# A change to a kernel

A Trainium2 kernel in raw Bass. Each change is traced through the code before it is run; then its result is given, and at the end why.

## The inputs

The reference program's inputs, by name, type and shape:

~~~text
x: float32 [16, 128, 128]
cond_1024: float32 [16, 128]
L0_cond_Wx: float32 [128, 512]
L0_cond_Wh: float32 [128, 512]
L0_cond_b: float32 [512]
L0_attn_W_theta: float32 [32, 128]
L0_attn_W_phi: float32 [32, 128]
L0_attn_W_g: float32 [128, 128]
L0_cond2_Wx: float32 [128, 512]
L0_cond2_Wh: float32 [128, 512]
L0_cond2_b: float32 [512]
L0_ffn_W1: float32 [128, 512]
L0_ffn_b1: float32 [512]
L0_ffn_W2: float32 [512, 128]
L0_ffn_b2: float32 [128]
~~~

## The kernel

This version passes the check below. Parts that the changes do not touch are left out, as marked.

~~~python
import math
from contextlib import ExitStack
import concourse.bass as bass
from concourse import mybir
def build(nc, x, cond, l1_wx, l1_wh, l1_b, w_theta, w_phi, w_g,
          l2_wx, l2_wh, l2_b, f_w1, f_b1, f_w2, f_b2, out):
    f32 = mybir.dt.float32
    bf16 = mybir.dt.bfloat16
    f16 = mybir.dt.float16
    ALU = mybir.AluOpType
    ACT = mybir.ActivationFunctionType
    NB, T, D = x.shape
    H = D
    LAT = w_theta.shape[0]
    P = 128
    CH = P // NB
    NCH = T // CH
# ... lines 18 to 25 stand in the diff
    Z_UNIT = 2.0 ** 10
    W_LOW, W_HIGH = 2.0 ** 8, 2.0 ** 18
    i32 = mybir.dt.int32
    EXPONENT = 0x7F800000
    ctx = ExitStack()
    with ctx:
        def sb(name, shape, dt=f32):
            return ctx.enter_context(nc.sbuf_tensor(name, shape, dt))
        def ps(name):
            return ctx.enter_context(nc.psum_tensor(name, [P, 512], f32))
        def sem(name):
            return ctx.enter_context(nc.semaphore(name))
        x_rows = sb("x_rows", [P, 2, D])
        xT = sb("xT", [P, NCH + 1, P])
        x2T = sb("x2T", [P, NCH + 1, P])
        xin = sb("xin", [P, 2, P])
        xres = sb("xres", [P, 2, P])
        ident = sb("ident", [P, P])
# ... lines 44 to 50 stand in the diff
        w_quarters = sb("w_quarters", [P, 4])
        w_diag = sb("w_diag", [P, P])
# ... lines 53 to 55 left out
        units = sb("units", [P, 2])
        exponent = sb("exponent", [P, 1], i32)
# ... lines 58 to 64 stand in the diff
        wtp = sb("wtp", [P, 2, D])
        wg_rows = sb("wg_rows", [P, D])
# ... lines 67 to 72 left out
        ogate = sb("ogate", [P, NB])
# ... lines 74 to 79 left out
        ring = sb("ring", [P, STEPS, NB])
# ... lines 81 to 93 left out
        fbank = [ps("fbank0"), ps("fbank1")]
        gbank, ibank, cell = ps("gbank"), ps("ibank"), ps("cell")
        bankU, bankV, bankY = ps("bankU"), ps("bankV"), ps("bankY")
        c_scan, tanhc = cell[:, 0:2 * NB], cell[:, 2 * NB:3 * NB]
# ... lines 98 to 102 left out
        def shared_cols(p, g):
            if g == GO:
                return bankV[:, (2 + p) * P:(3 + p) * P]
            return (gbank if g == GG else ibank)[:, p * P:(p + 1) * P]
        ident_ready = sem("ident_ready")
        weights2_loaded = sem("weights2_loaded")
        cond_loaded = sem("cond_loaded")
        rows_loaded = [sem("rows_loaded0"), sem("rows_loaded1")]
        x_transposed = sem("x_transposed")
# ... lines 112 to 125 stand in the diff
        f_ready = [sem("f_ready1"), sem("f_ready2")]
        g_ready = [sem("g_ready1"), sem("g_ready2")]
        i_ready = [sem("i_ready1"), sem("i_ready2")]
        o_ready = [sem("o_ready1"), sem("o_ready2")]
        f_done = [sem("f_done1"), sem("f_done2")]
        scan_inputs = [sem("scan_inputs1"), sem("scan_inputs2")]
        h_inputs = [sem("h_inputs1"), sem("h_inputs2")]
        scale_made = [sem("scale_made1"), sem("scale_made2")]
# ... lines 134 to 137 left out
        high_ready = sem("high_ready")
        o_done = [sem("o_done1"), sem("o_done2")]
        c_ready = [sem("c_ready1"), sem("c_ready2")]
        h_ready = [sem("h_ready1"), sem("h_ready2")]
        hi_ready = [sem("hi_ready1"), sem("hi_ready2")]
# ... lines 143 to 150 stand in the diff
        outer_ready = sem("outer_ready")
        p_kept = sem("p_kept")
# ... lines 153 to 173 left out
        def gate_cols(g):
            return slice(g * H, (g + 1) * H)
        x_ctb = x.rearrange("b (c t) d -> c t b d", t=CH)
        out_tb = out.rearrange("b (c t) d -> c t b d", t=CH)
        def h_unit(layer):
            return scale[layer][:, 0:1]
        def w_unit(layer):
            return scale[layer][:, 1:2]
        def h_back(layer):
            return scale[layer][:, 2:3]
        def pair_back(layer):
# ... lines 185 to 205 stand in the diff
            def move_rows(c, slot):
                sp.wait_ge(rows_kept, c + 3 + (c == NCH - 1))
                sp.dma_start(rows_t[c * CH:(c + 1) * CH, :, :], rows[:, slot, :]).then_inc(rows_moved[slot], 16)
            for c in range(NCH):
# ... lines 210 to 233 left out
            with sp.Fori(1, ITER) as i:
# ... lines 235 to 241 left out
                sp.wait_ge(y_copied, c2 + 3)
                sp.dma_start(out_tb[bass.ds(c2, 1)].rearrange("o t b d -> (o t) b d"), y_sb[:, 0, :]
                             ).then_inc(y_stored[0], 16)
            store(NCH - 1, 1, NCH + 1)
            for slot in range(2):
# ... lines 247 to 253 stand in the diff
                                    pattern=[[-1, P]], channel_multiplier=1).then_inc(ident_ready, 1)
            nc.gpsimd.memset(wtp[:], 0.0).then_inc(wtp_cleared, 1)
            pool.wait_ge(wtp_cleared, 1)
# ... lines 257 to 267 stand in the diff
                           allow_slow_non_contiguous=True).then_inc(weights2_loaded, 16)
            pool.dma_start(b2[:], f_b2.unsqueeze(0).broadcast_to([P, D])).then_inc(weights2_loaded, 16)
            nc.gpsimd.memset(x2T[:, NCH, :], 0.0).then_inc(set2_ready, 1)
        UP_BANKS = [bankU, gbank, fbank[0], cell]
        @block.tensor
        def _(pe):
            def gate_out(p, g):
# ... lines 275 to 286 stand in the diff
                for k in range(n):
                    nc.tensor.matmul(fbank[k % 2][:, :], warm_w[:], warm_four, start=True, stop=True)
            def fill(p, n):
# ... lines 290 to 302 stand in the diff
                        pe.wait_ge(seeded, after_seeds[g])
                    for part in parts:
                        last = nc.tensor.matmul(step_out(p, t, g), wh_parts[layer][:, part, gate_cols(g)],
                                                h[:, (s - 1) % STEPS, :],
                                                start=False, stop=True, skip_group_check=True)
                    return last
                pe.wait_ge(h_ready[layer], count)
                nc.tensor.matmul(step_out(p, t, GF), whf[layer][:], ring[:, (s - 1) % STEPS, :],
                                 start=False, stop=True, skip_group_check=True).then_inc(f_ready[layer], 1)
                pe.wait_ge(hi_ready[layer], count)
                passes(h_hi, GG, (0, 1))
                passes(h_hi, GI, (0,))
                pe.wait_ge(lo_ready[layer], count)
# ... lines 316 to 358 stand in the diff
                                 ).then_inc(proj_ready, 1)
            def row_products(half, bank):
                nc.tensor.matmul(bank[:, 0:2 * D], ring[:, CH * half:CH * half + CH, :].rearrange("p t b -> p (t b)"),
# ... lines 362 to 370 left out
            def beside1(i, s, first=False, last=False):
                p, t = s // CH, s % CH
                if t == 0:
                    pe.wait_ge(rows_loaded[1 - p], i * 16 + 16 * (p + 1))
# ... lines 375 to 392 stand in the diff
                    if first:
                        pe.wait_ge(hist_cleared, 1)
                    nc.tensor.matmul(bankU[:, 0:2 * P], proj_at[:], first_two, start=True, stop=True
                                     ).then_inc(queries_ready, 1)
                if t == 4 and not no_history:
                    pe.wait_ge(queries_kept, i * 2 + (p + 1))
                    pe.wait_ge(rows_kept, i * 2 + (p + 2))
                    score_products(0, ring[:, CH * (1 - p):CH * (2 - p), :].rearrange("p t b -> p (t b)"), 0, 2 * P
                                   ).then_inc(scores_ready, 1)
# ... lines 402 to 432 stand in the diff
                    early_attention(rows[:, p, D:2 * D], 0, 0, 2 * P)
# ... lines 434 to 447 stand in the diff
                beside1(0, s, first=True)
            with pe.Fori(1, ITER - 1) as i:
# ... lines 450 to 462 left out
            nc.tensor.matmul(fbank[1][:, 0:D], last_keys, proj[:, 0, :], start=True, stop=True).then_inc(rows_ready, 1)
            fill(1, 1)
# ... lines 465 to 472 stand in the diff
            project_gate(1, 0, GI, x2T[:, 0, :]).then_inc(i_ready[1], 1)
# ... lines 474 to 480 stand in the diff
                for k in range(2):
                    last = nc.tensor.matmul(bankU[:, P * k:P * k + P],
# ... lines 483 to 485 left out
            LATE = T - STEPS
            def attend_pair(q):
# ... lines 488 to 490 left out
                for k in range(2):
                    last = nc.tensor.matmul(bankY[:, LATE * k:LATE * k + LATE],
# ... lines 493 to 504 left out
            for s in range(STEPS):
                if s > 0:
                    step(1, s, s, x2_read=2 if s == 2 else None,
                         after_seeds={2: {GG: 3 * NCH + 1, GI: 3 * NCH + 2}, 3: {GO: 3 * NCH + 3},
# ... lines 509 to 521 left out
                if s == 2:
                    pe.wait_ge(rows_moved[1], 16 * (ITER + 1))
                    pe.wait_ge(rows_moved[0], 16 * (ITER + 2))
# ... lines 525 to 530 stand in the diff
                if s in (10, 11, 12):
                    if s == 10:
                        pe.wait_ge(p_kept, NB // 2)
                    for j in ((0,), (1,), (2, 3))[s - 10]:
                        last = ffn_up(0, j)
# ... lines 536 to 544 stand in the diff
                        pe.wait_ge(o_done[1], s + 1)
                        last = project_gate(1, 1, g, x2T[:, 1, :])
                    if s == 3:
                        last.then_inc(x2_projected, 1)
# ... lines 549 to 567 left out
            with pe.Fori(1, ITER) as i:
                for s in range(STEPS):
                    p, t = s // CH, s % CH
                    c = i * 2 + p
                    step(1, s, i * STEPS + s,
                         after_seeds={SEEDED[t - 1]: c * 3 + (3 * NCH + t)} if t in (1, 2, 3) else {})
# ... lines 574 to 577 left out
                    if t == 1:
                        for j in range(2, 4):
                            last = ffn_up(1 - p, j)
# ... lines 581 to 593 left out
                    if t == 6:
                        fill(p, FILL2[t])
                        pe.wait_ge(relu_done, c * 4 + 4)
                        ffn_down(3).then_inc(y_ready, 1)
# ... lines 598 to 604 stand in the diff
                    if t in (3, 6, 7):
                        pe.wait_ge(seeded, c * 3 + (3 * NCH + {3: 1, 6: 2, 7: 3}[t]))
                        pe.wait_ge(o_done[1], i * STEPS + (s + 1))
                        last = project_gate(1, 1 - p, {3: GG, 6: GI, 7: GO}[t], xin[:, 1 - p, :])
# ... lines 609 to 618 left out
            for j in range(NJ):
# ... lines 620 to 623 left out
                last = ffn_down(j)
            last.then_inc(y_ready, 1)
        @block.scalar
        def _(act):
            act.dma_start(wh[0][:], l1_wh).then_inc(wh1_loaded, 16)
            act.dma_start(wx[0][:], l1_wx).then_inc(wx1_loaded, 16)
            act.wait_ge(consts_ready, 1)
            nc.scalar.activation(warm[:], warm_w[:, 0:1], ACT.Sigmoid)
            act.wait_ge(cond_transposed, 1)
# ... lines 633 to 643 stand in the diff
                if k == 2:
# ... lines 645 to 651 stand in the diff
                if s == 12:
                    act.wait_ge(scale_made[1], SCALED + 4)
                    nc.scalar.mul(wh_parts[1][:, 0, :], wh[1][:], w_unit(1)).then_inc(parts_ready[1], 1)
                if s == 13:
                    nc.scalar.mul(wh_rest[:], wh[1][:], w_unit(1)).then_inc(parts_ready[1], 1)
# ... lines 657 to 664 stand in the diff
                    act.sem_inc(f_done[layer], 1)
# ... lines 666 to 707 stand in the diff
                    nc.scalar.mul(xT[:, bass.ds(c, 1), :].rearrange("p c n -> p (c n)"),
                                  bankU[:, 0:P], Z_UNIT).then_inc(xT_kept, 1)
                if first and s == 7:
                    nc.scalar.copy(same_batch[:].rearrange("p (c n) -> p c n", c=2),
                                   bankY[:, 3 * P:4 * P].unsqueeze(1).broadcast_to([P, 2, P])).then_inc(rows_kept, 1)
                if t == 2 and not (first and p == 0):
                    keep_rows(p, i, i * 2 + p)
                if first and s == 3:
                    act.sem_inc(queries_kept, 1)
# ... lines 717 to 731 stand in the diff
                    step(0, s, i * STEPS + s)
# ... lines 733 to 750 stand in the diff
                    nc.scalar.copy(p_batch[:, 2 * q:2 * q + 2, :].rearrange("p a n -> p (a n)"),
                                   bankU[:, 0:2 * D]).then_inc(p_kept, 1)
            with act.Fori(1, ITER) as i:
# ... lines 754 to 760 stand in the diff
                                     bias=b1[:, j:j + 1]).then_inc(relu_act_done, 1)
# ... lines 762 to 770 stand in the diff
            nc.vector.memset(exponent[:], EXPONENT).then_inc(units_set, 1)
            dve.wait_ge(ident_ready, 2)
            nc.vector.tensor_copy(batch_of[:].rearrange("p (t b) -> p t b", b=NB),
                                  ident[0:NB, 0:NB].unsqueeze(1).broadcast_to([NB, CH, NB])).then_inc(batch_ready, 1)
# ... lines 775 to 783 left out
            def top_of(layer, top):
                dve.wait_ge(top_ready[layer], 1)
                nc.vector.tensor_reduce(w_top[:], top, axis=mybir.AxisListType.X, op=ALU.max
                                        ).then_inc(scale_made[layer], 1)
            def power_of(layer, made):
                dve.wait_ge(scale_made[layer], made)
                nc.vector.tensor_tensor(out=w_pow[:].bitcast(i32), in0=w_top[:].bitcast(i32), in1=exponent[:],
                                        op=ALU.bitwise_and).then_inc(scale_made[layer], 1)
                dve.wait_ge(scale_made[layer], made + 1)
                nc.vector.tensor_scalar(w_pow[:], w_pow[:], W_LOW, W_HIGH, ALU.max, ALU.min
                                        ).then_inc(scale_made[layer], 1)
            def inverse_of(layer, made):
                dve.wait_ge(scale_made[layer], made)
                nc.vector.tensor_tensor(out=w_inv[:].bitcast(i32), in0=w_pow[:].bitcast(i32), in1=exponent[:],
                                        op=ALU.bitwise_xor).then_inc(scale_made[layer], 1)
            def units_of(layer, made):
                nc.vector.tensor_scalar(scale[layer][:, 0:1], w_pow[:], 2.0 ** 5 / W_LOW, None,
                                        ALU.mult).then_inc(scale_made[layer], 1)
# ... lines 802 to 841 stand in the diff
                                        op=ALU.mult).then_inc(hi_ready[layer], 1)
# ... lines 843 to 850 stand in the diff
            def early_x2(c):
                dve.wait_ge(early_attn_ready, c + 1)
                nc.vector.scalar_tensor_tensor(out=x2T[:, c, :], in0=xT[:, c, :], scalar=1.0 / Z_UNIT,
                                               in1=bankV[:, P * c:P * c + P], op0=ALU.mult, op1=ALU.add
                                               ).then_inc(x2_first, 1)
            def beside1(i, s):
                p, t = s // CH, s % CH
                if t == 5 and isinstance(i, int) and p == 0:
                    dve.sem_inc(scores_kept, 1)
                elif t == 5:
                    dve.wait_ge(scores_ready, i * 2 + (p + 1))
                    keep_scores(2 * P)
                if t == CH - 1 and (p == 0 or isinstance(i, int)):
                    if isinstance(i, int):
                        keep_first(p)
                    else:
                        keep_late(0, i * STEPS - CH)
# ... lines 868 to 873 stand in the diff
                nc.vector.tensor_copy(hist_late[:, :, bass.ds(at_col, CH)].rearrange("p b t -> p t b"),
                                      ring[:, CH * p:CH * p + CH, :]).then_inc(hist_done, 1)
            def rest_of_second(cols):
                dve.wait_ge(parts_ready[1], 2)
# ... lines 878 to 884 stand in the diff
                if s == 6:
                    dve.wait_ge(scale_made[1], 4)
                    nc.vector.tensor_reduce(w_most[1][:], w_quarters[:], axis=mybir.AxisListType.X, op=ALU.max
                                            ).then_inc(scale_made[1], 1)
# ... lines 889 to 891 left out
                if s == 8:
                    power_of(1, 7)
                if s == 9:
                    inverse_of(1, 9)
# ... lines 896 to 902 stand in the diff
                    rest_of_second(slice(2 * H, 4 * H))
            with dve.Fori(1, ITER) as i:
# ... lines 905 to 987 left out
~~~

## The check

Each version is built for the chip and then run in the instruction-level simulator with its race detector on. The run must end, and the outputs must be finite and agree with the reference within bounds. A version can fail by a data race, a semaphore race, a deadlock, NaN or inf, wrong values, a read of memory that it has not written, or a refusal by the build. The simulator fills memory that was never written with NaN and refuses most reads of bytes that still belong to an earlier tile. The race detector takes semaphore waits and drains, with what follows from them, as order. Queue order serves between TensorE's matmuls and transposes, except in the row-tile case below; on another engine it does not order a compute instruction's write after an earlier compute instruction's read, whatever the distance. It also counts as data races, when nothing orders them, two engines on one PSUM bank and 32-partition quadrant, reads included; two matmuls from different row tiles of one tiling mode into one bank and quadrant; and two Pool instructions in which different Q7 cores both read or both write the same 16 partitions, the cores being counted from each operand's start partition. A wait on an engine's compute instruction covers its earlier compute instructions. Most reads of SBUF or PSUM bytes last written under another tensor's name are refused, padding included.

## Change 1, to the kernel above

~~~diff
--- before.py
+++ after.py
@@ -18,8 +18,8 @@
     ITER = NCH // 2
     STEPS = 2 * CH
     NJ = f_w1.shape[1] // P
-    FILL1 = [0, 4, 1, 2, 1, 4, 2, 4]
-    FILL2 = [2, 2, 1, 2, 2, 3, 2, 3]
+    FILL1 = [1, 4, 1, 2, 1, 4, 2, 4]
+    FILL2 = [2, 2, 2, 2, 2, 3, 2, 3]
     GI, GF, GO, GG = range(4)
     SEEDED = [GG, GI, GO]
     SC_OUT = 1.0 / math.sqrt(D)
@@ -44,7 +44,8 @@
         ones = sb("ones", [P, P])
         wx = [sb(f"wx{n}", [P, 4 * H]) for n in (1, 2)]
         wh = [sb(f"wh{n}", [P, 4 * H]) for n in (1, 2)]
-        bias = [sb(f"bias{n}", [P, 4 * H]) for n in (1, 2)]
+        bias_rows = [sb(f"bias_rows{n}", [4, H]) for n in (1, 2)]
+        bias_cols = [sb(f"bias_cols{n}", [P, 4]) for n in (1, 2)]
         cond_rows = sb("cond_rows", [NB, H])
         h0 = sb("h0", [P, NB])
         w_most = [sb(f"w_most{n}", [P, 1]) for n in (1, 2)]
@@ -58,7 +59,8 @@
         scale = [sb(f"scale{n}", [P, 4]) for n in (1, 2)]
         unit_fill = [sb(f"unit_fill{n}", [P, NB]) for n in (1, 2)]
         ogate_h = sb("ogate_h", [P, NB])
-        seeds = [sb(f"seeds{n}", [P, 3, P]) for n in (1, 2)]
+        blank = sb("blank", [P, P])
+        h_first = sb("h_first", [P, 2, NB])
         wh_parts = [sb(f"wh_parts{n}", [P, 2, 4 * H], f16) for n in (1, 2)]
         wh_rest = sb("wh_rest", [P, 4 * H])
         whf = [sb(f"whf{n}", [P, H]) for n in (1, 2)]
@@ -112,14 +114,18 @@
         xT_kept = sem("xT_kept")
         cond_transposed = sem("cond_transposed")
         wtp_cleared = sem("wtp_cleared")
-        bias1_cleared = sem("bias1_cleared")
+        bias1_transposed = sem("bias1_transposed")
+        bias1_kept = sem("bias1_kept")
+        bias2_transposed = sem("bias2_transposed")
+        bias2_kept = sem("bias2_kept")
         attn_w_loaded = sem("attn_w_loaded")
         proj_ready = sem("proj_ready")
         consts_ready = sem("consts_ready")
         wx1_loaded = sem("wx1_loaded")
         wh1_loaded = sem("wh1_loaded")
         bias1_loaded = sem("bias1_loaded")
-        bias2_cleared = sem("bias2_cleared")
+        bias2_loaded = sem("bias2_loaded")
+        wx2_loaded = sem("wx2_loaded")
         set2_ready = sem("set2_ready")
         h0_kept = sem("h0_kept")
         rows_kept = sem("rows_kept")
@@ -143,8 +149,8 @@
         lo_ready = [sem("lo_ready1"), sem("lo_ready2")]
         parts_ready = [sem("parts_ready1"), sem("parts_ready2")]
         hist_done = sem("hist_done")
-        bias_spread = sem("bias_spread")
-        seeds2_kept = sem("seeds2_kept")
+        pool_parts = sem("pool_parts")
+        first_kept = sem("first_kept")
         seeded = sem("seeded")
         rows_ready = sem("rows_ready")
         rows_moved = [sem("rows_moved0"), sem("rows_moved1")]
@@ -185,21 +191,18 @@
             return scale[layer][:, 3:4]
         def part(layer, which, g):
             return wh_parts[layer][:, which, gate_cols(g)]
-        def rest_of_first(dve, g):
-            dve.wait_ge(high_ready, {GG: 1, GI: 2, GO: 3}[g])
-            nc.vector.scalar_tensor_tensor(out=part(0, 1, g), in0=wh[0][:, gate_cols(g)], scalar=w_unit(0),
-                                           in1=part(0, 0, g), op0=ALU.mult, op1=ALU.subtract
-                                           ).then_inc(parts_ready[0], 1)
-        PARTS = [1 + 3, 3 + 2]
+        def i_and_o(tile):
+            return tile.rearrange("p (a b n) -> p a b n", a=2, b=2)[:, :, 0, :]
+        PARTS = 3 + 2
         SCALED = 10
         SET2 = 1 + 2 + 1
         def at(eng, value):
             return value if isinstance(value, int) else eng.snap(value)
         @block.sync
         def _(sp):
+            sp.dma_start(cond_rows[:], cond).then_inc(cond_loaded, 16)
             sp.dma_start(x_rows[:, 0, :], x_ctb[0]).then_inc(rows_loaded[0], 16)
-            sp.wait_ge(bias1_cleared, 1)
-            sp.dma_start(bias[0][0:1, :], l1_b.unsqueeze(0)).then_inc(bias1_loaded, 16)
+            sp.dma_start(bias_rows[0][:], l1_b.rearrange("(g n) -> g n", g=4)).then_inc(bias1_loaded, 16)
             sp.dma_start(x_rows[:, 1, :], x_ctb[1]).then_inc(rows_loaded[1], 16)
             sp.sem_inc(rows_moved[0], 32)
             sp.sem_inc(rows_moved[1], 16)
@@ -247,7 +250,6 @@
                 sp.wait_ge(y_stored[slot], 16 * (NCH // 2 + 1 + slot))
         @block.gpsimd
         def _(pool):
-            pool.dma_start(cond_rows[:], cond).then_inc(cond_loaded, 16)
             nc.gpsimd.memset(ident[:], 0.0).then_inc(ident_ready, 1)
             pool.wait_ge(ident_ready, 1)
             nc.gpsimd.affine_select(out=ident[:], in_=ident[:], compare_op=ALU.not_equal, fill=1.0, base=0,
@@ -257,11 +259,20 @@
             pool.dma_start(wtp[0:LAT, 0, :], w_theta).then_inc(attn_w_loaded, 16)
             pool.dma_start(wtp[0:LAT, 1, :], w_phi).then_inc(attn_w_loaded, 16)
             pool.dma_start(wg_rows[:], w_g).then_inc(attn_w_loaded, 16)
-            nc.gpsimd.memset(bias[1][:], 0.0).then_inc(bias2_cleared, 1)
-            pool.wait_ge(bias2_cleared, 1)
-            pool.dma_start(bias[1][0:1, :], l2_b.unsqueeze(0)).then_inc(weights2_loaded, 16)
-            pool.dma_start(wx[1][:], l2_wx).then_inc(weights2_loaded, 16)
+            pool.dma_start(bias_rows[1][:], l2_b.rearrange("(g n) -> g n", g=4)).then_inc(bias2_loaded, 16)
             pool.dma_start(wh[1][:], l2_wh).then_inc(wh2_loaded, 16)
+            pool.dma_start(wx[1][:], l2_wx).then_inc(wx2_loaded, 16)
+            pool.wait_ge(scale_made[0], 8)
+            nc.gpsimd.tensor_scalar(i_and_o(wh_parts[0][:, 0, :]), i_and_o(wh[0][:]), w_unit(0), None,
+                                    ALU.mult).then_inc(pool_parts, 1)
+            nc.gpsimd.tensor_scalar(i_and_o(wh_rest[:]), i_and_o(wh[0][:]), w_unit(0), None,
+                                    ALU.mult).then_inc(pool_parts, 1)
+            pool.wait_ge(pool_parts, 2)
+            nc.gpsimd.tensor_tensor(out=i_and_o(wh_parts[0][:, 1, :]), in0=i_and_o(wh_rest[:]),
+                                    in1=i_and_o(wh_parts[0][:, 0, :]), op=ALU.subtract).then_inc(pool_parts, 1)
+            pool.wait_ge(h_ready[0], 2)
+            nc.gpsimd.tensor_scalar(ring[:, 0:2, :], h_first[:], h_unit(0), 1.0 / Z_UNIT, ALU.mult,
+                                    ALU.mult).then_inc(first_kept, 1)
             pool.dma_start(w1[:], f_w1).then_inc(weights2_loaded, 16)
             pool.dma_start(w2[:], f_w2.rearrange("(j p) d -> p j d", p=P)).then_inc(weights2_loaded, 16)
             pool.dma_start(b1[:], f_b1.rearrange("(j p) -> p j", p=P),
@@ -275,12 +286,9 @@
                 return fbank[p][:, 0:P] if g == GF else shared_cols(p, g)
             def step_out(p, t, g):
                 return gate_out(p, g)[:, NB * t:NB * t + NB]
-            def bias_gate(layer, p, g, start=False):
-                return nc.tensor.matmul(gate_out(p, g), bias[layer][:, gate_cols(g)], ones[:],
-                                        start=start or g == GF, stop=False, skip_group_check=True)
             def project_gate(layer, p, g, tile):
                 return nc.tensor.matmul(gate_out(p, g), wx[layer][:, gate_cols(g)], tile,
-                                        start=False, stop=False, skip_group_check=True)
+                                        start=g == GF, stop=False, skip_group_check=True)
             warm_four = warm_w[:].unsqueeze(1).broadcast_to([P, 4, P])
             warm_three = warm_w[:].unsqueeze(1).broadcast_to([P, 3, P])
             def keep_warm(n):
@@ -290,13 +298,18 @@
                 for _ in range(n):
                     nc.tensor.matmul(fbank[1 - p][:, P:4 * P], warm_w[:], warm_three, start=False, stop=True,
                                      skip_group_check=True)
-            def initial(layer, g):
-                return nc.tensor.matmul(step_out(0, 0, g), wh[layer][:, gate_cols(g)], h0[:], start=False,
+            def initial(layer, g, start=False):
+                return nc.tensor.matmul(step_out(0, 0, g), wh[layer][:, gate_cols(g)], h0[:], start=start,
                                         stop=True, skip_group_check=True)
+            def unscaled_step(s):
+                pe.wait_ge(h_ready[0], s)
+                for g, done in ((GF, f_ready), (GG, g_ready), (GI, i_ready), (GO, o_ready)):
+                    nc.tensor.matmul(step_out(0, s, g), wh[0][:, gate_cols(g)], h_first[:, s - 1, :], start=False,
+                                     stop=True, skip_group_check=True).then_inc(done[0], 1)
             def top_product(layer, out, made=2):
                 pe.wait_ge(scale_made[layer], made)
                 nc.tensor.matmul(out, ones[:], w_diag[:], start=True, stop=True).then_inc(top_ready[layer], 1)
-            def step(layer, s, count, o_parts=None, after_seeds={}, x2_read=None):
+            def step(layer, s, count, after_seeds={}, x2_read=None):
                 p, t = s // CH, s % CH
                 def passes(h, g, parts):
                     if h is h_hi and 0 in parts and g in after_seeds:
@@ -316,43 +329,42 @@
                 passes(h_lo, GG, (0, 1)).then_inc(g_ready[layer], 1)
                 passes(h_hi, GI, (1,))
                 passes(h_lo, GI, (0, 1)).then_inc(i_ready[layer], 1)
-                if o_parts:
-                    pe.wait_ge(parts_ready[layer], o_parts)
                 if x2_read:
                     pe.wait_ge(x2_first, x2_read)
                 passes(h_hi, GO, (0, 1))
                 passes(h_lo, GO, (0, 1)).then_inc(o_ready[layer], 1)
             first_two = hist[:, 0:2, :].rearrange("p c n -> p (c n)")
             pe.wait_ge(consts_ready, 1)
-            keep_warm(6)
+            keep_warm(4)
             pe.wait_ge(consts_ready, 2)
             nc.tensor.matmul(bankV[:, :], zeros[:, 0:P], warm_four, start=True, stop=True, skip_group_check=True)
+            pe.wait_ge(cond_loaded, 16)
             pe.wait_ge(ident_ready, 2)
-            pe.wait_ge(cond_loaded, 16)
             nc.tensor.transpose(bankY[:, 0:NB], cond_rows[:], ident[0:NB, 0:NB]).then_inc(cond_transposed, 1)
+            fill(0, 2)
+            pe.wait_ge(h0_kept, 1)
+            pe.wait_ge(wh1_loaded, 16)
+            initial(0, GG, start=True)
+            initial(0, GI, start=True)
+            fill(0, 1)
             pe.wait_ge(rows_loaded[0], 16)
             nc.tensor.transpose(bankU[:, 0:P], x_rows[:, 0, :], ident[:]).then_inc(x_transposed, 1)
-            top_product(0, fbank[1][:, 0:P])
             pe.wait_ge(bias1_loaded, 16)
-            bias_gate(0, 0, GG, start=True)
-            pe.wait_ge(wh1_loaded, 16)
-            pe.wait_ge(h0_kept, 1)
-            initial(0, GG)
-            bias_gate(0, 0, GI, start=True)
-            initial(0, GI)
+            nc.tensor.transpose(cell[:, P:P + 4], bias_rows[0][:], ident[0:4, 0:4]).then_inc(bias1_transposed, 1)
+            top_product(0, bankY[:, 2 * P:3 * P])
             pe.wait_ge(xT_kept, 1)
             pe.wait_ge(wx1_loaded, 16)
             project_gate(0, 0, GG, xT[:, 0, :]).then_inc(g_ready[0], 1)
             project_gate(0, 0, GI, xT[:, 0, :]).then_inc(i_ready[0], 1)
-            bias_gate(0, 0, GO)
             initial(0, GO)
             project_gate(0, 0, GO, xT[:, 0, :]).then_inc(o_ready[0], 1)
-            bias_gate(0, 0, GF)
             project_gate(0, 0, GF, xT[:, 0, :]).then_inc(f_ready[0], 1)
-            def attention_weights():
+            def attention_scores():
                 pe.wait_ge(attn_w_loaded, 48)
                 nc.tensor.matmul(bankY[:, 0:P], wtp[:, 1, :], wtp[:, 0, :], start=True, stop=True)
-                nc.tensor.matmul(bankY[:, 2 * P:3 * P], wtp[:, 0, :], wtp[:, 1, :], start=True, stop=True)
+                nc.tensor.matmul(bankY[:, 2 * P:3 * P], wtp[:, 0, :], wtp[:, 1, :], start=True, stop=True
+                                 ).then_inc(proj_ready, 1)
+            def attention_values():
                 nc.tensor.transpose(bankY[:, P:2 * P], wg_rows[:], ident[:])
                 pe.wait_ge(batch_ready, 1)
                 nc.tensor.matmul(bankY[:, 3 * P:4 * P], batch_of[:], batch_of[:], start=True, stop=True
@@ -375,18 +387,17 @@
                     nc.tensor.transpose(bankU[:, 0:P], x_rows[:, 1 - p, :], ident[:]).then_inc(x_transposed, 1)
                 no_history = first and p == 0
                 if first and s == 1:
-                    attention_weights()
+                    attention_scores()
                 if first and s == 2:
+                    attention_values()
                     pe.sem_inc(rows_ready, 1)
                     pe.sem_inc(queries_ready, 1)
                     pe.sem_inc(scores_ready, 1)
+                if first and s == CH:
+                    pe.wait_ge(first_kept, 1)
                 if t == 0 and not (first and s == 0):
                     pe.wait_ge(rows_kept, i * 2 + (p + 1))
                     row_products(1 - p, bankY)
-                if t == 0:
-                    if first and s == 0:
-                        pe.wait_ge(scale_made[0], 3)
-                    bias_gate(int(last), 1 - p, GF)
                 if t == 2:
                     pe.wait_ge(xT_kept, i * 2 + (p + 2))
                 if t == 2 and not no_history:
@@ -402,31 +413,25 @@
                 if t == 2 and not last:
                     project_gate(0, 1 - p, GF, rhs(i, p))
                 if first and s == 5:
-                    pe.wait_ge(weights2_loaded, 96)
-                    for k, g in enumerate(SEEDED):
-                        nc.tensor.matmul(bankU[:, k * P:(k + 1) * P], bias[1][:, gate_cols(g)], ones[:],
-                                         start=True, stop=True).then_inc(bias_spread, 1)
-                elif no_history:
-                    fill(0, (0, 0, 2, 2, 3, 0, 4, 3)[s])
+                    pe.wait_ge(bias2_loaded, 16)
+                    nc.tensor.transpose(bankU[:, 2 * P:2 * P + 4], bias_rows[1][:], ident[0:4, 0:4]
+                                        ).then_inc(bias2_transposed, 1)
+                if no_history:
+                    fill(0, (2, 1, 1, 2, 3, 4, 4, 3)[s])
                 else:
                     fill(p, FILL1[t])
                 if last:
                     fill(p, {2: 1, 3: 1, 4: 1}.get(t, 0))
                     due = {3: (GG,), 5: (GI,), 7: (GO,)}
-                elif no_history:
-                    due = {3: (GG,), 4: (GI,), 5: (GO,)}
                 else:
                     due = {3: (GG, GI), 4: (GO,)}
                 for g in due.get(t, ()):
-                    pe.wait_ge(seeded, t - 2 if no_history else i * 6 + (3 * p + 3))
+                    pe.wait_ge(seeded, i * 6 + (3 * p + 3))
                     pe.wait_ge(o_done[0], i * STEPS + (s + 1))
                     if last:
                         initial(1, g)
                     else:
                         project_gate(0, 1 - p, g, rhs(i, p))
-                if first and s in (0, 2, 3):
-                    pe.wait_ge(o_done[0], s + 1)
-                    bias_gate(0, 1, SEEDED[max(s - 1, 0)]).then_inc(bias_spread, 1)
                 if t == 6 and not no_history:
                     pe.wait_ge(scores_kept, i * 2 + (p + 1))
                     pe.wait_ge(o_done[0], i * STEPS + (s + 1))
@@ -434,14 +439,15 @@
             def seeds_before(c, t):
                 return {1: {GG: c * 3 + 1, GI: c * 3 + 2}, 2: {GO: c * 3 + 3}}.get(t, {})
             for s in range(STEPS):
-                if s == 1:
-                    pe.wait_ge(parts_ready[0], 3)
-                if s > 0:
-                    step(0, s, s, o_parts=PARTS[0] if s == 1 else None,
-                         after_seeds=seeds_before(1, s - CH) if s > CH else
-                         {SEEDED[s - 3]: s - 2} if 3 <= s <= 5 else {})
+                if s == 3:
+                    pe.wait_ge(parts_ready[0], 2)
+                    pe.wait_ge(pool_parts, 3)
+                if s in (1, 2):
+                    unscaled_step(s)
+                elif s > 0:
+                    step(0, s, s, after_seeds=seeds_before(1, s - CH) if s > CH else {})
                 if s == 7:
-                    pe.wait_ge(seeds2_kept, 1)
+                    pe.wait_ge(bias2_kept, 1)
                     top_product(1, bankU[:, 3 * P:4 * P], 6)
                 if s == 8:
                     pe.wait_ge(scale_made[1], 7)
@@ -465,8 +471,6 @@
             pe.wait_ge(rows_kept, NCH + 2)
             pe.wait_ge(scores_kept, NCH + 1)
             early_attention(rows[:, 0, D:2 * D], 0, 0, P).then_inc(early_attn_ready, 1)
-            pe.wait_ge(rows_kept, NCH + 3)
-            bias_gate(1, 1, GF)
             fill(1, 1)
             pe.wait_ge(x2_first, 1)
             project_gate(1, 0, GG, x2T[:, 0, :]).then_inc(g_ready[1], 1)
@@ -474,7 +478,7 @@
             project_gate(1, 0, GO, x2T[:, 0, :]).then_inc(o_ready[1], 1)
             project_gate(1, 0, GF, x2T[:, 0, :]).then_inc(f_ready[1], 1)
             pe.sem_inc(x2_projected, 1)
-            pe.wait_ge(parts_ready[1], PARTS[1])
+            pe.wait_ge(parts_ready[1], PARTS)
             def outer_pair(q):
                 if q >= 1:
                     pe.wait_ge(p_kept, q)
@@ -525,6 +529,7 @@
                 if 2 <= s < 2 + NB // 2:
                     outer_pair(s - 2)
                 if s == 2:
+                    pe.wait_ge(rows_kept, NCH + 3)
                     project_gate(1, 1, GF, x2T[:, 1, :])
                 if 4 <= s < 4 + NB // 2:
                     attend_pair(s - 4)
@@ -536,9 +541,8 @@
                     if s == 12:
                         last.then_inc(hidden_ready, 2)
                 if s == 13:
-                    bias_gate(1, 0, GF)
                     project_gate(1, 0, GF, x2T[:, 2, :])
-                fill(s // CH, {3: 1, 13: 1, 14: 1, 15: 2}.get(s, 0))
+                fill(s // CH, {3: 1, 13: 2, 14: 1, 15: 2}.get(s, 0))
                 if s in (2, 3):
                     for g in ((GG,), (GI, GO))[s - 2]:
                         pe.wait_ge(seeded, 3 * NCH + 2 * s - 3)
@@ -598,7 +602,6 @@
                     if t == 2:
                         pe.wait_ge(xin_loaded[1 - p], i * 16 + 16)
                     if t == 2:
-                        bias_gate(1, 1 - p, GF)
                         project_gate(1, 1 - p, GF, xin[:, 1 - p, :])
                     if t not in (5, 6):
                         fill(p, FILL2[t])
@@ -633,11 +636,10 @@
             nc.scalar.mul(h0[:], bankY[:, 0:NB], Z_UNIT).then_inc(h0_kept, 1)
             act.wait_ge(x_transposed, 1)
             nc.scalar.mul(xT[:, 0, :], bankU[:, 0:P], Z_UNIT).then_inc(xT_kept, 1)
-            def high_of_first(g):
-                nc.scalar.mul(part(0, 0, g), wh[0][:, gate_cols(g)], w_unit(0)).then_inc(high_ready, 1)
+            act.sem_inc(seeded, 3)
             def keep_proj(k):
                 if k == 0:
-                    act.wait_ge(proj_ready, 1)
+                    act.wait_ge(proj_ready, 2)
                     nc.scalar.mul(proj[:, 0, :], bankY[:, 0:P], pair_back(0))
                 if k == 1:
                     nc.scalar.mul(proj[:, 1, :], bankY[:, P:2 * P], h_back(0))
@@ -645,7 +647,7 @@
                     nc.scalar.mul(proj_at[:], bankY[:, 2 * P:3 * P], pair_back(0)).then_inc(rows_kept, 1)
             def set_layer2(s):
                 if s == 5:
-                    act.wait_ge(weights2_loaded, 96)
+                    act.wait_ge(wx2_loaded, 16)
                     nc.scalar.mul(wx[1][:, 0:2 * H], wx[1][:, 0:2 * H], Z_UNIT).then_inc(set2_ready, 1)
                 if s == 14:
                     nc.scalar.mul(wx[1][:, 2 * H:4 * H], wx[1][:, 2 * H:4 * H], Z_UNIT).then_inc(set2_ready, 1)
@@ -657,8 +659,11 @@
                 if s == 14:
                     nc.scalar.mul(whf[1][:], wh[1][:, gate_cols(GF)], w_unit(1)).then_inc(parts_ready[1], 1)
                 if s == 15:
+                    act.wait_ge(weights2_loaded, 64)
                     nc.scalar.mul(w1[:], w1[:], h_back(1)).then_inc(set2_ready, 1)
-            def step(layer, s, n, first=False, opening=False):
+            def gate_bias(layer, g):
+                return bias_cols[layer][:, g:g + 1]
+            def step(layer, s, n, opening=False):
                 p, t = s // CH, s % CH
                 n1 = n + 1
                 if opening:
@@ -666,42 +671,34 @@
                 else:
                     act.wait_ge(f_ready[layer], n1)
                     nc.scalar.activation(fgate[:], fbank[p][:, NB * t:NB * t + NB],
-                                         ACT.Sigmoid, scale=1.0 / Z_UNIT).then_inc(f_done[layer], 1)
-                if first:
-                    act.wait_ge(scale_made[0], SCALED - 2)
-                    high_of_first(GG)
-                    high_of_first(GI)
+                                         ACT.Sigmoid, bias=gate_bias(layer, GF), scale=1.0 / Z_UNIT).then_inc(f_done[layer], 1)
+                if opening and layer == 0:
+                    act.wait_ge(bias1_kept, 1)
                 act.wait_ge(g_ready[layer], n1)
                 nc.scalar.activation(g_slots, shared_cols(p, GG)[:, NB * t:NB * t + NB],
-                                     ACT.Tanh, scale=1.0 / Z_UNIT).then_inc(scan_inputs[layer], 1)
+                                     ACT.Tanh, bias=gate_bias(layer, GG), scale=1.0 / Z_UNIT).then_inc(scan_inputs[layer], 1)
                 act.wait_ge(i_ready[layer], n1)
                 nc.scalar.activation(i_slots, shared_cols(p, GI)[:, NB * t:NB * t + NB],
-                                     ACT.Sigmoid, scale=1.0 / Z_UNIT).then_inc(scan_inputs[layer], 1)
-                if first:
-                    high_of_first(GO)
+                                     ACT.Sigmoid, bias=gate_bias(layer, GI), scale=1.0 / Z_UNIT).then_inc(scan_inputs[layer], 1)
                 act.wait_ge(o_ready[layer], n1)
                 nc.scalar.activation(ogate[:], shared_cols(p, GO)[:, NB * t:NB * t + NB],
-                                     ACT.Sigmoid, scale=1.0 / Z_UNIT).then_inc(o_done[layer], 1)
+                                     ACT.Sigmoid, bias=gate_bias(layer, GO), scale=1.0 / Z_UNIT).then_inc(o_done[layer], 1)
                 act.wait_ge(c_ready[layer], n1)
                 nc.scalar.activation(tanhc, c_psum, ACT.Tanh).then_inc(h_inputs[layer], 1)
             def keep_rows(slot, i, c, bank=bankY):
                 act.wait_ge(rows_moved[slot], i * 16 + 16)
                 act.wait_ge(rows_ready, c + 1)
                 nc.scalar.copy(rows[:, slot, :], bank[:, 0:2 * D]).then_inc(rows_kept, 1)
-            def keep_seeds(k):
-                act.wait_ge(bias_spread, k + 1)
-                nc.scalar.copy(seeds[0][:, k, :], shared_cols(1, SEEDED[k])).then_inc(seeded, 1)
-            def seed(layer, p, kinds):
+            def clear(p, kinds):
                 for k in kinds:
-                    nc.scalar.copy(shared_cols(1 - p, SEEDED[k]), seeds[layer][:, k, :]).then_inc(seeded, 1)
-            def beside1(i, s, first=False, last=False):
+                    nc.scalar.copy(shared_cols(1 - p, SEEDED[k]), blank[:]).then_inc(seeded, 1)
+            def beside1(i, s, first=False):
                 p, t = s // CH, s % CH
                 if first and s == 6:
-                    act.wait_ge(bias_spread, 6)
-                    nc.scalar.copy(seeds[1][:].rearrange("p k n -> p (k n)"), bankU[:, 0:3 * P]
-                                   ).then_inc(seeds2_kept, 1)
+                    act.wait_ge(bias2_transposed, 1)
+                    nc.scalar.copy(bias_cols[1][:], bankU[:, 2 * P:2 * P + 4]).then_inc(bias2_kept, 1)
                 if t < 2 and not (first and s < 2):
-                    seed(int(last), p, ((0, 1), (2,))[t])
+                    clear(p, ((0, 1), (2,))[t])
                 if t == 1:
                     c = at(act, i * 2 + (p + 1))
                     act.wait_ge(x_transposed, i * 2 + (p + 2))
@@ -717,15 +714,17 @@
                 elif t == 3:
                     act.wait_ge(queries_ready, i * 2 + (p + 1))
                     nc.scalar.copy(queries[:], bankU[:, 0:2 * P]).then_inc(queries_kept, 1)
-                if first and 2 <= s <= 4:
-                    keep_seeds(s - 2)
             for s in range(STEPS):
-                step(0, s, s, first=s == 0, opening=s == 0)
+                step(0, s, s, opening=s == 0)
+                if s == 1:
+                    act.wait_ge(scale_made[0], 8)
+                    nc.scalar.mul(part(0, 0, GG), wh[0][:, gate_cols(GG)], w_unit(0)).then_inc(high_ready, 1)
+                    act.wait_ge(consts_ready, 3)
+                if s == 3:
+                    act.wait_ge(scale_made[0], SCALED)
                 beside1(0, s, first=True)
-                if s == 1:
-                    act.wait_ge(scale_made[0], SCALED)
-                if 2 <= s <= 4:
-                    keep_proj(s - 2)
+                if s in (3, 4, 6):
+                    keep_proj((3, 4, 6).index(s))
                 set_layer2(s)
             with act.Fori(1, ITER - 1) as i:
                 for s in range(STEPS):
@@ -733,18 +732,19 @@
                     beside1(i, s)
             for s in range(STEPS):
                 step(0, s, (ITER - 1) * STEPS + s)
-                beside1(ITER - 1, s, last=s >= CH)
+                beside1(ITER - 1, s)
             act.wait_ge(rows_ready, NCH + 1)
             act.wait_ge(rows_moved[0], ITER * 16 + 16)
             nc.scalar.copy(rows[:, 0, D:2 * D], bankU[:, D:2 * D]).then_inc(rows_kept, 1)
             act.wait_ge(rows_ready, NCH + 2)
             nc.scalar.copy(rows[:, 0, 0:D], fbank[1][:, 0:D]).then_inc(rows_kept, 1)
+            act.wait_ge(bias2_kept, 1)
             for s in range(STEPS):
                 step(1, s, s, opening=s == 0)
                 if s == 0:
                     act.wait_ge(rows0_ready, 1)
                     nc.scalar.copy(rows0[:], bankU[:, 0:D]).then_inc(rows0_kept, 1)
-                seed(1, s // CH, {1: (0, 1), 2: (2,), 11: (0, 1), 12: (2,)}.get(s, ()))
+                clear(s // CH, {1: (0, 1), 2: (2,), 11: (0, 1), 12: (2,)}.get(s, ()))
                 if 2 <= s < 2 + NB // 2:
                     q = s - 2
                     act.wait_ge(outer_ready, q + 1)
@@ -754,7 +754,7 @@
                 for s in range(STEPS):
                     step(1, s, i * STEPS + s)
                     if s % CH < 3:
-                        seed(1, s // CH, (s % CH,))
+                        clear(s // CH, (s % CH,))
             for j in (1, 3):
                 act.wait_ge(hidden_ready, NCH + 1 + j)
                 nc.scalar.activation(relu[:, j, :], UP_BANKS[j][:, P * j:P * j + P], ACT.Relu,
@@ -762,9 +762,9 @@
         @block.vector
         def _(dve):
             nc.vector.memset(warm_w[:], 1.0).then_inc(consts_ready, 1)
-            nc.vector.memset(bias[0][:], 0.0).then_inc(bias1_cleared, 1)
             nc.vector.memset(ones[:], Z_UNIT)
             nc.vector.memset(zeros[:], 0.0).then_inc(consts_ready, 1)
+            nc.vector.memset(blank[:], 0.0).then_inc(consts_ready, 1)
             nc.vector.memset(hist[:, 1, :], 0.0).then_inc(hist_cleared, 1)
             nc.vector.memset(units[:, 0:1], 0.5 * W_LOW * 2.0 ** 5).then_inc(units_set, 1)
             nc.vector.memset(units[:, 1:2], 0.5 * W_LOW * 2.0 ** -5).then_inc(units_set, 1)
@@ -802,40 +802,57 @@
                 dve.wait_ge(scale_made[layer], made)
                 nc.vector.tensor_scalar(scale[layer][:, 1:3], units[:], w_inv[:], None,
                                         ALU.mult).then_inc(scale_made[layer], 1)
-            def fills_of(layer, made):
+            def fill_of(layer, made):
                 dve.wait_ge(scale_made[layer], made)
                 nc.vector.tensor_scalar(unit_fill[layer][:], ones[:, 0:NB], h_unit(layer), 1.0 / Z_UNIT,
                                         ALU.mult, ALU.mult).then_inc(scale_made[layer], 1)
+            def pair_of(layer):
                 nc.vector.tensor_scalar(scale[layer][:, 3:4], h_back(layer), h_back(layer), SC_OUT,
                                         ALU.mult, ALU.mult).then_inc(scale_made[layer], 1)
+            dve.sem_inc(hi_ready[0], 2)
+            dve.sem_inc(lo_ready[0], 2)
             dve.wait_ge(units_set, 3)
             most_of(w_most[0][:], slice(0, 4 * H), 0, wh1_loaded)
             spread_most(0, 1)
-            top_of(0, fbank[1][:, 0:P])
-            power_of(0, 3)
-            inverse_of(0, 5)
-            units_of(0, 6)
-            fills_of(0, 8)
-            nc.vector.tensor_scalar(whf[0][:], wh[0][:, gate_cols(GF)], w_unit(0), None,
-                                    ALU.mult).then_inc(parts_ready[0], 1)
-            rest_of_first(dve, GG)
-            def step(layer, s, n, first=False, opening=False):
+            dve.wait_ge(bias1_transposed, 1)
+            nc.vector.tensor_copy(bias_cols[0][:], cell[:, P:P + 4]).then_inc(bias1_kept, 1)
+            top_of(0, bankY[:, 2 * P:3 * P])
+            def units_beside(s):
+                if s == 0:
+                    power_of(0, 3)
+                    inverse_of(0, 5)
+                    units_of(0, 6)
+                if s == 1:
+                    nc.vector.tensor_scalar(whf[0][:], wh[0][:, gate_cols(GF)], w_unit(0), None,
+                                            ALU.mult).then_inc(parts_ready[0], 1)
+                    dve.wait_ge(high_ready, 1)
+                    nc.vector.scalar_tensor_tensor(out=part(0, 1, GG), in0=wh[0][:, gate_cols(GG)], scalar=w_unit(0),
+                                                   in1=part(0, 0, GG), op0=ALU.mult, op1=ALU.subtract
+                                                   ).then_inc(parts_ready[0], 1)
+            def step(layer, s, n, unscaled=False, opening=False):
                 n1 = n + 1
                 if not opening:
                     dve.wait_ge(f_done[layer], n1)
                     nc.vector.tensor_tensor(out=fc_slots, in0=fgate[:], in1=c_psum,
                                             op=ALU.mult).then_inc(scan_inputs[layer], 1)
+                if unscaled and s == 1:
+                    fill_of(0, 8)
+                if unscaled and s == 2:
+                    pair_of(0)
                 dve.wait_ge(scan_inputs[layer], n * 3 + 3)
                 nc.vector.tensor_tensor_scan(out=c_scan, data0=scan_mul, data1=scan_add, initial=0.0,
                                              op0=ALU.mult, op1=ALU.add).then_inc(c_ready[layer], 1)
-                if first:
-                    rest_of_first(dve, GI)
                 dve.wait_ge(o_done[layer], n1)
-                if first:
+                if unscaled and s == 2:
                     dve.wait_ge(scale_made[0], SCALED - 1)
-                nc.vector.tensor_tensor(out=ogate_h[:], in0=ogate[:], in1=unit_fill[layer][:],
+                nc.vector.tensor_tensor(out=ogate_h[:], in0=ogate[:],
+                                        in1=ones[:, 0:NB] if unscaled and s < 2 else unit_fill[layer][:],
                                         op=ALU.mult).then_inc(h_inputs[layer], 1)
                 dve.wait_ge(h_inputs[layer], n * 2 + 2)
+                if unscaled and s < 2:
+                    nc.vector.tensor_tensor(out=h_first[:, s, :], in0=tanhc, in1=ogate_h[:],
+                                            op=ALU.mult).then_inc(h_ready[layer], 1)
+                    return
                 nc.vector.tensor_tensor(out=ring[:, s, :], in0=tanhc, in1=ogate_h[:],
                                         op=ALU.mult).then_inc(h_ready[layer], 1)
                 nc.vector.tensor_tensor(out=h_hi[:, s, :], in0=tanhc, in1=ogate_h[:],
@@ -843,8 +860,6 @@
                 dve.wait_ge(hi_ready[layer], n1)
                 nc.vector.tensor_tensor(out=h_lo[:, s, :], in0=ring[:, s, :], in1=h_hi[:, s, :],
                                         op=ALU.subtract).then_inc(lo_ready[layer], 1)
-                if first:
-                    rest_of_first(dve, GO)
             def keep_scores(n):
                 nc.vector.tensor_tensor(out=scores[:, 0:n], in0=bankY[:, 2 * P:2 * P + n], in1=same_batch[:, 0:n],
                                         op=ALU.mult).then_inc(scores_kept, 1)
@@ -868,6 +883,7 @@
                 if s == 0 and not isinstance(i, int):
                     keep_late(1, i * STEPS - STEPS)
             def keep_first(p):
+                dve.wait_ge(first_kept, 1)
                 nc.vector.tensor_copy(hist[:, p, :].rearrange("p (t b) -> p t b", b=NB),
                                       ring[:, CH * p:CH * p + CH, :]).then_inc(hist_done, 1)
             def keep_late(p, at_col):
@@ -878,7 +894,8 @@
                 nc.vector.tensor_tensor(out=wh_parts[1][:, 1, cols], in0=wh_rest[:, cols], in1=wh_parts[1][:, 0, cols],
                                         op=ALU.subtract).then_inc(parts_ready[1], 1)
             for s in range(STEPS):
-                step(0, s, s, first=s == 0, opening=s == 0)
+                step(0, s, s, unscaled=s < 3, opening=s == 0)
+                units_beside(s)
                 beside1(0, s)
                 if 2 <= s < 6:
                     most_of(w_quarters[:, s - 2:s - 1], gate_cols(s - 2), 1, wh2_loaded)
@@ -896,7 +913,8 @@
                 if s == 10:
                     units_of(1, 10)
                 if s == 11:
-                    fills_of(1, 12)
+                    fill_of(1, 12)
+                    pair_of(1)
                 if s == 14:
                     rest_of_second(slice(0, H))
                 if s == 15:
~~~

### Trace

Step 1. The hunks in order.
- FILL1/FILL2: dummy matmul counts.
- Buffers: `bias` becomes `bias_rows` [4,H] and `bias_cols` [P,4]. `seeds` becomes `blank`. `h_first` is new.
- Semaphores: `bias1_transposed`, `bias1_kept`, `bias2_*`, `wx2_loaded`, `pool_parts` and `first_kept` are new. The spread and cleared semaphores go.
- SP: the cond and bias DMAs.
- Pool: i/o parts of `wh_parts[0]` through `wh_rest`, then a `ring[:, 0:2, :]` rebuild.
- PE: `bias_gate` goes, GF projects with start=True, `initial` may start, and `unscaled_step` covers s=1,2. The top product moves to `bankY`, bias transposes go to `cell` and `bankU`, and waits move.
- ACT: bias operands, `clear`, later `keep_proj`.
- DVE: units are made beside s=0..2, and s<2 writes `h_first`.

Step 2. Opening on PE. NB=16 and CH=8, since P//NB=CH and the FILL lists have 8 entries. The cond transpose writes `bankY[:, 0:16]`; ACT reads it and raises `h0_kept`. `top_product(0, bankY[:, 2 * P:3 * P])` comes after `pe.wait_ge(h0_kept, 1)`, so that read is over. `xT_kept` 1 precedes the s=0 transpose into `bankU`. The transpose into `cell[:, P:P+4]` is read by DVE after `bias1_transposed`, and the scan and tanh writes of `cell` come later and elsewhere (columns 0..47). ACT enters its gates only after `bias1_kept`. Lines 775-783 are left out and show no access either way.

Step 3. Do the written-bits still work without the bias matmul? `initial(0, GG, start=True)` clears the bits of `gbank` and sets columns 0..15. The projection with start=False adds there and overwrites 16..127, as the Trainium skill's PSUM page states for flag-less matmuls. Half 1 has clear bits, so its first projection overwrites. `ibank` behaves alike. `bankV` was zeroed with bits set, so GO adds to 0. GF takes start=True on its single projection. Later halves are zeroed by `clear`, which is right whether the bit is set or clear.

Step 4. Bias meaning. `l1_b` viewed as (g n) and transposed gives column g = gate g, matching `gate_cols`. The activation computes func(scale*in+bias), and the bank holds Z_UNIT times the value with scale 1/Z_UNIT, so a raw bias is right. `bias_cols[1]` is written by ACT, and `act.wait_ge(bias2_kept, 1)` stands before layer 2.

Step 5. Scale counts for layer 1. spread gives 2, top 3, power 4 and 5, inverse 6, units 7 and 8, `fill_of` 9, `pair_of` 10. Pool and ACT wait for 8 before `w_unit`. Step s=2 waits 9 before `unit_fill`. ACT waits 10 at s=3 before `pair_back`. Every value agrees with its reader.

Step 6. Unscaled steps. At s=0,1, `ogate*ones` is 1024·o, so `h_first` = 1024·h. `wh[0]` raw times that has Z_UNIT scale. DVE reads `ones` after `units_set` 3, which covers the earlier memset. At s=2 ring, hi and lo are made. The pre-increment of 2 makes `hi_ready` and `lo_ready` 3, which PE awaits at s=3, and h_ready is 1, 2, 3. At s=1 and s=2 `ogate_h` is rewritten only after `o_done`, which descends from `h_ready` through PE, so the earlier reads are ordered.

Step 7. Can s=1 deadlock? DVE waits `high_ready` 1 after its step 1. ACT raises it after its step 1 and scale 8, made by DVE beside s=0. ACT then waits `consts_ready` 3, an early memset. Pool waits 8, then its own 2, then `h_ready` 2. PE waits `parts_ready` 2 and `pool_parts` 3 at s=3. None of these depends on a later PE step, so no cycle forms.

Step 8. Pool work. `i_and_o` picks blocks 0 and 2, which are GI and GO. GG comes from ACT and DVE, GF from `whf`. The third operation waits `pool_parts` 2, as the Trainium skill's GPSIMD page requires where cores might differ; all operands start at partition 0 anyway. All are SBUF operands, legal for Pool. ACT overwrites `wh_rest` at s=13, after PE passed `pool_parts` 3 and fed ACT.

Step 9. Are ring slots 0 and 1 read before Pool fills them? Their value is 1024·h·unit/1024, the same as the other slots. Step 3 reads slot 2. `keep_first` at s=7 waits `first_kept`, and PE waits it at s=8 before `row_products`. DVE rewrites slot 0 in step 16, after its own wait at s=7. No early reader is printed.

Step 10. `bankY` next. Scores at s=1 come after `h_ready` 1, which lies behind `top_of` in DVE order. ACT reads only after `proj_ready` 2, reached at s=2. `rows_kept` becomes 1 at s=6 and 2 at s=7; PE's s=8 wait is 0+1+1=2. In `bankU`, the s=5 transpose is read at s=6, and the s=7 top product waits `bias2_kept`.

Step 11. Seeded counts. `act.sem_inc(seeded, 3)`, then s=8 gives 5 and s=9 gives 6. `seeds_before(1, t)` asks 4, 5, then 6. The middle loop adds 6 per trip, matching i*6. In the last trip `initial(1, g)` still waits for seeded and `o_done` and adds to zeros. Projections at s=3,4 wait `o_done` s+1, so ACT has left the bank.

Step 12. Removed waits. `weights2_loaded` now counts w1, w2, b1, b2 = 64, awaited by ACT at s=15 before `w1`. `wx2_loaded` guards `wx[1]`. `rows_kept` NCH+3 moves to s=2, before the projection into `fbank[1]`. Between them the printed writes go to `fbank[0]` or other banks, `fill(1, 1)` included. Step 1's `h_ready` also lies behind that ACT copy. Lines 474-521 are partly left out.

Step 13. Fills. `fill(p, n)` writes columns P.. of `fbank[1-p]`, so the new count at t=2 lands in the same bank beside the GF projection. FILL1[0] at t=0 comes after the `h_ready` that ends ACT's reads of that bank. No printed reader uses those columns in layer 1. SBUF use shrinks.

Step 14. Weighing. No fault was found. The riskiest new access is Pool's late write of `ring[:, 0:2, :]`; it is closed by `pe.wait_ge(first_kept, 1)` at s=8 and `dve.wait_ge(first_kept, 1)` in `keep_first`. The remaining risk lies in the left-out lines around `cell` and the layer change. The forecast is a pass.

Verdict before the run: it passes the check (chance of passing: 83 in 100).

### Result

The version passed the check. It also gave the right result on a Trainium2 chip.

## Why change 1 passed

A near version failed with a data race:

~~~text
PsumBankConflict: PSUM bank conflict (core 0): PE WRITE(bankU) and the earlier Activation READ(bankU) both use PSUM bank 5, partitions 0-31, and nothing orders them: the earlier instruction is Activation instruction #45 and engine PE is only synchronized with Activation instructions through #44.
Prior Instruction I-2244 : ACT TensorCopy wait:S[bias2_transposed]>=1 out=[dt.float32@bias_cols2_set:[[4, 128], [1, 4]]] in=[dt.float32@bankU_set+256:[[512, 128], [1, 4]]]  update:S[bias2_kept]++1
[cut]
~~~

From that version to this one:

~~~diff
--- before.py
+++ after.py
@@ -448,4 +448,5 @@
                     step(0, s, s, after_seeds=seeds_before(1, s - CH) if s > CH else {})
                 if s == 7:
+                    pe.wait_ge(bias2_kept, 1)
                     top_product(1, bankU[:, 3 * P:4 * P], 6)
                 if s == 8:
~~~

The easiest place to break was the new layer-2 bias transpose in `bankU`. PE writes `bankU[:, 2 * P:2 * P + 4]` at s=5. ACT copies it to `bias_cols[1]` in `beside1` at s=6, and at s=7 PE writes `bankU[:, 3 * P:4 * P]` with `top_product`. The columns differ, but bank and quadrants are the same.

PE's waits before that write do not reach the copy. `h_ready[0]` at 7 follows ACT's tanh of s=6, which ACT issues before the copy. `scale_made[1]` at 6 follows DVE work that needs no later ACT instruction. The message agrees: the read is Activation #45 and PE is synchronized only through #44. It names the `TensorCopy` from `bankU_set+256`, which is column 2P, that increments `bias2_kept`.

The one differing line, `pe.wait_ge(bias2_kept, 1)`, makes PE wait for that copy. Before the change `pe.wait_ge(seeds2_kept, 1)` held the same place.

The rule is in the check's text, the message and the Trainium skill's PSUM page: two engines on one bank and quadrant need an order, whatever the columns. On a chip an overlap would raise `PSUM_COLLISION`. The near version was not run there.

The trace in hindsight. The forecast was right. Step 10 decided it: "the s=7 top product waits `bias2_kept`" is exactly the line that the near version lacks, though the step did not show that `h_ready` 7 stops at the tanh of s=6. The last step ranked Pool's write of `ring[:, 0:2, :]` as riskiest; the near run points to `bankU` instead.

Recounted: scale values 2 to 10, seeded 3, 5, 6, `rows_kept` 2 at s=8, and four DMAs making 64 all hold. 

Steps 2, 9, 12 and 13 rested partly on left-out lines around `cell`, early readers of `ring`, and the layer change. The pass settles those doubts for the checker; the chip run gave the right result.

To carry over. When a small result is moved into a PSUM bank that another engine evacuates, check that the next write anywhere in that bank and quadrant waits for the evacuation itself. A step's usual semaphore may cover only the instructions issued before the copy.
